# A change to a kernel

A Trainium2 kernel in raw Bass. Each change is traced through the code before it is run; then its result is given, and at the end why.

## The inputs

From the reference program:

~~~python
kernel_name = 'mk_xattn_seq_d2_seqx_r4_f9a3ee'
~~~

The reference program's inputs, by name, type and shape:

~~~text
x: float32 [128, 128, 256]
ctx_1024: float32 [128, 128, 256]
mask_1x1xSxS2_fk1: float32 [1, 1, 128, 128]
mask_Bx1x1xS2_fk0: float32 [128, 1, 1, 128]
L0_xattn_mask: float32 [256, 256]
L0_xattn_wq: float32 [128, 16, 3]
L0_xattn_wk: float32 [128, 16, 3]
L0_xattn_wv: float32 [128, 16, 3]
L0_xattn_gamma: float32 [128]
L0_xattn_beta: float32 [128]
L1_xattn_mha1_wq: float32 [256, 256]
L1_xattn_mha1_bq: float32 [256]
L1_xattn_mha1_wk: float32 [256, 256]
L1_xattn_mha1_bk: float32 [256]
L1_xattn_mha1_wv: float32 [256, 256]
L1_xattn_mha1_bv: float32 [256]
L1_xattn_mha1_wo: float32 [256, 256]
L1_xattn_mha1_bo: float32 [256]
L1_xattn_mha2_wq: float32 [256, 256]
L1_xattn_mha2_bq: float32 [256]
L1_xattn_mha2_wk: float32 [256, 256]
L1_xattn_mha2_bk: float32 [256]
L1_xattn_mha2_wv: float32 [256, 256]
L1_xattn_mha2_bv: float32 [256]
L1_xattn_mha2_wo: float32 [256, 256]
L1_xattn_mha2_bo: float32 [256]
L1_xattn_ffn_w1: float32 [256, 1024]
L1_xattn_ffn_b1: float32 [1024]
L1_xattn_ffn_w2: float32 [1024, 256]
L1_xattn_ffn_b2: float32 [256]
L1_xattn_ln1_g: float32 [256]
L1_xattn_ln1_b: float32 [256]
L1_xattn_ln2_g: float32 [256]
L1_xattn_ln2_b: float32 [256]
L1_xattn_ln3_g: float32 [256]
L1_xattn_ln3_b: float32 [256]
~~~

## The kernel

This version passes the check below. Parts that the changes do not touch are left out, as marked.

~~~python
import itertools
from contextlib import ExitStack
import concourse.bass as bass
from concourse import mybir
F32 = mybir.dt.float32
BF16 = mybir.dt.bfloat16
F32R = mybir.dt.float32r
ALU = mybir.AluOpType
ACT = mybir.ActivationFunctionType
P = 128
D = 16
TILES = 4
TOK = TILES * P
CHUNKS = 16
HI, MID, LO = range(3)
SLOTS = [(HI, HI), (HI, MID), (HI, LO), (MID, HI), (MID, MID), (LO, HI)]
STACK = len(SLOTS) * D
# ... lines 18 to 20 left out
PLANS = (
# ... lines 22 to 41 left out
    dict(
# ... lines 43 to 62 left out
        bias_slot=3,
# ... lines 64 to 87 left out
class Unit:
    def __init__(self, k, par):
        self.k, self.par = k, par
        self.u = 2 * k + par
    def plus(self, n):
        at = self.par + n
        return Unit(self.k + at // 2, at % 2)
    def number(self):
        return self.u if isinstance(self.u, int) else None
def wait(eng, sem, value):
    if isinstance(value, int) and value <= 0:
        return
    eng.wait_ge(sem, value)
# ... lines 101 to 119 left out
class WorkBanks:
# ... lines 121 to 127 left out
    def before(self, t, place):
        if t.number() is None:
            return len(self.uses) * t.u + place + self.before(Unit(1, 0), 0) - 2 * len(self.uses)
        return sum(0 <= i + off < self.n for i in range(-3, t.u + 1)
                   for p, (_, _, off, _) in enumerate(self.uses) if i < t.u or p < place)
    def number(self, u, what, step):
        place, off = self.at[what, step]
        return self.before(u.plus(-off), place)
    def free(self, u, what, step):
        place, off = self.at[what, step]
        t, place = u.plus(-off), place - 2
        while t.number() is None or t.number() >= -3:
            if place < 0:
                t, place = t.plus(-1), place + len(self.uses)
# ... lines 142 to 149 left out
def exists(unit, n):
    at = unit.number()
    return at is None or 0 <= at < n
# ... lines 153 to 158 left out
def constants(nc, top, mid, l0, io, c):
    def sb(name, shape, dt=F32):
        c[name] = top.enter_context(nc.sbuf_tensor(name, shape, dt))
        return c[name]
    def sb_mid(name, shape, dt=F32):
        c[name] = mid.enter_context(nc.sbuf_tensor(name, shape, dt))
        return c[name]
    def sb_l0(name, shape, dt=F32):
        c[name] = l0.enter_context(nc.sbuf_tensor(name, shape, dt))
        return c[name]
    L = io["x"].shape[2]
# ... lines 170 to 174 left out
    rows = {n: sb(n, [P, L]) for n in ("ln2_g", "ln2_b")}
# ... lines 176 to 183 left out
    c["weights"] = {"mha2": [carried[:, n, :, :] for n in range(4)]}
    mask1 = sb_mid("mask1", [P, P])
    mask1t = sb_mid("mask1t", [P, P])
    rows.update({n: sb_mid(n, [P, L]) for n in ("ln1_g", "ln1_b", "mha1_bo")})
# ... lines 188 to 193 stand in the diff
    c["next_w_hi"] = top.enter_context(nc.semaphore("next_w_hi"))
    c["next_w_lo"] = top.enter_context(nc.semaphore("next_w_lo"))
    c["mask2_stored"] = top.enter_context(nc.semaphore("mask2_stored"))
    rows.update({n: sb_l0(n, [P, L]) for n in ("mha2_bo", "ffn_b2")})
    conv = {n: sb_l0(f"conv_{n}", [P, 3, P]) for n in "qkv"}
# ... lines 199 to 296 left out
    def turn_bias(pe, bank):
# ... lines 298 to 301 left out
                mm = nc.tensor.matmul(bank[:, i * L:(i + 1) * L], bvw[:, 2 * i + kt, :], c["weights"][m][3][:, kt, :],
                                      start=(kt == 0), stop=(kt == 1))
        mm.then_inc(bvwo, 1)
    def add_bias(dve, bank):
# ... lines 306 to 315 left out
def attention(nc, top, scope, c, io, phase):
    conv = phase == 0
    name = ("l0", "mha1", "mha2")[phase]
    H = 8 if conv else 16
    QUADS = H // 4
    KT = 2 if conv else 1
    BU = TILES // KT
    N = io["x"].shape[0] // BU
    GROUPS = H // 8
    HALVES = 2 * GROUPS
# ... lines 326 to 329 left out
    L = io["x"].shape[2]
    KEYS = KT * P
    SH = 512 // KEYS
    SCORED = STACK + (3 if phase == 2 else 0)
    STACKED = SCORED + 3
    ONES = (2 if phase == 2 else 1) * 16
    RING = 8
    def own(n, shape, dt=F32):
        return scope.enter_context(nc.sbuf_tensor(f"{name}_{n}", shape, dt))
    shared = c["shared"] if not conv else {}
    def sb(n, shape, dt=F32):
        if n not in shared:
            shared[n] = scope.enter_context(nc.sbuf_tensor(f"{'l0' if conv else 'mha'}_{n}", shape, dt))
        return shared[n]
    signals = c["signals"][phase % 2]
    stage0, stage1 = c["signals"]
    def sem(n):
        if n not in signals:
            signals[n] = top.enter_context(nc.semaphore(f"{('even', 'odd')[phase % 2]}_{n}"))
        return signals[n]
    if conv:
        x_pad = sb("x_pad", [P, 2, BU, L + 2])
        c_pad = sb("c_pad", [P, 2, BU, L + 2])
        x_parts = [sb(f"{n}_parts", [P, 2, 2, BU, L + 2], F32R) for n in ("x", "c")]
    else:
        xin = sb("xin", [P, 2, 2, TOK])
        x_rounded = sb("x_rounded", [P, 2, 2, TOK], F32R)
    if phase == 2:
        cin = own("cin", [P, 2, TOK])
        c_odd = own("c_odd", [P, 2, 2, TOK], F32R)
    if phase == 1:
# ... lines 361 to 369 stand in the diff
        if conv:
            return (x_pad, c_pad)[n][:, par, :, :]
        return cin[:, :, :] if n else xin[:, par if phase == 1 else 0, :, :]
    def x_part(n, par, part):
# ... lines 374 to 376 left out
            return c_odd[:, part, :, :]
# ... lines 378 to 398 stand in the diff
        merged = sb("merged", [P, 2, H * D])
# ... lines 400 to 413 left out
    work, sbank, tbank, pvbank, fbank = bank[0:2], bank[2:4], bank[4:6], bank[6], bank[7]
    if phase == 1:
        work, sbank = sbank, work
    const_ready, row_ready = sem("const_ready"), sem("row_ready")
# ... lines 418 to 424 left out
    work_mm, work_out = sem("work_mm"), sem("work_out")
    mid_done = sem("mid_done")
    rest_step, split_done = sem("rest_step"), sem("split_done")
    stack_in = [[sem(f"stack_in{p}{half}") for half in range(2)] for p in range(2)]
    score_mm, score_max = sem("score_mm"), sem("score_max")
    max_step, max_split = sem("max_step"), sem("max_split")
    max_in = [sem(f"max_in{i}") for i in range(2)]
    att_mm, att_masked, att_exp, att_pv = sem("att_mm"), sem("att_masked"), sem("att_exp"), sem("att_pv")
# ... lines 433 to 459 left out
    HALF_SIDE = [(g, side) for side in range(2) for g in range(GROUPS)]
    FILLS = [(s, pair[0], (0, 1)) for s, pair in enumerate(SLOTS) if conv and pair[0] == pair[1]]
    FILLS += [(s, pair[side], (side,)) for s, pair in enumerate(SLOTS) for side in range(2)
              if not (conv and pair[0] == pair[1])]
    FILLS.sort(key=lambda fill: fill[2][-1])
    FILLED = len(FILLS) + (1 if phase == 2 else 0)
    def place(side, h):
        return 2 * h + side if conv else H * side + 2 * (h % 8) + h // 8
    def side_of(sides):
        if len(sides) == 2:
            return slice(0, 2 * H)
        return slice(sides[0], 2 * H, 2) if conv else slice(H * sides[0], H * sides[0] + H)
    def att_chunks():
        return [(j, q, kt) for j in range(TILES) for q in range(QUADS) for kt in range(KT)]
    ATT = att_chunks()
    SCO = [(j, h) for j in range(TILES) for h in range(0, H, SH)]
    assert len(ATT) == len(SCO) == CHUNKS
    plan = PLANS[phase]
    SCORE_SLOT, PV_LAG = plan["score"], plan["pv_lag"]
    SPLIT_SLOT = plan.get("split_slot")
    DVE_MASKS = [i for i in range(CHUNKS) if phase != 2 and i not in plan["pe_masks"]]
    banks = WorkBanks(plan["work"], N)
# ... lines 482 to 484 left out
    WARM_UP = 64
# ... lines 486 to 492 left out
    def splits_in(t, slot):
        return [(t.plus(off), half) for off in (0, 1) for half in range(2)
                if SCORE_SLOT[8 * half + 7] + plan["split_lag"] == slot + 16 * (1 - off)
                and exists(t.plus(off), N)]
    def finish_in(t, slot, step):
        return [(t.plus(off), j) for off in (0, -1) for j in range(TILES)
                if 4 * j + plan["steps"][step] == slot - 16 * off and exists(t.plus(off), N)]
    def vector_in(t, slot, pos, steps="dve_steps"):
        return [(t.plus(off), j, step) for off in (0, -1) for j in range(TILES) for step, at in plan[steps].items()
# ... lines 502 to 509 stand in the diff
    def turned(u, j, back=0):
        v, i = u.plus((j - back) // TILES), (j - back) % TILES
        return work_count(v, "turn_y", i) if exists(v, N) else 0
    def projected(u, i):
# ... lines 514 to 529 stand in the diff
        def load(u, n):
            if phase == 2:
                if u.number() in (0, 1):
                    sp.wait_ge(stage1["work_mm"], c["stage1_values"])
# ... lines 534 to 537 left out
                elif exists(u.plus(-1), N):
                    wait(sp, work_mm, work_count(u.plus(-1), "project", GROUPS - 1))
            if phase == 1 and u.number() in (0, 1):
                for p in range(2):
                    sp.wait_ge(stage0[f"stored{p}"], c["stage0_stored"] * (u.u + 1))
            if phase != 2 and n == 0 and exists(u.plus(-2), N):
                wait(sp, work_mm, work_count(u.plus(-2), "values", VSTEPS - 1))
            if conv:
                sp.dma_start((x_pad, c_pad)[n][:, u.par, :, 1:L + 1], (x_units, c_units)[n][u.u]).then_inc(xin_ld[u.par], 16)
# ... lines 547 to 558 stand in the diff
        def load_resid(u):
            if conv:
                wait(sp, z_done, TILES * (u.u - 1))
            else:
                wait(sp, stored[u.par], 16 * STORES * u.k)
                if phase == 2 and u.number() == 0:
                    sp.wait_ge(stage1["stored0"], 16 * STORES * (N // 2))
            sp.dma_start(resid[:, u.par, :].rearrange("p (b d) -> p b d", b=TILES),
                         res_units[u.u]).then_inc(resid_ld[u.par], 16)
        def fill_stack(u, half):
            fill_side(sp, u, half, 0)
            fill_side(sp, u, half, 1)
        def store(u):
# ... lines 572 to 576 left out
            wait(sp, work_out, turned(u, TILES - 1))
# ... lines 578 to 581 left out
                sp.dma_start(out_cols[u.u], y_t[:, 0, :]).then_inc(stored[u.par], 16)
        def start():
# ... lines 584 to 597 stand in the diff
                fill_ones(1)
            if phase == 1 and t.number() == -3:
                load(t.plus(3), 0)
                load(t.plus(4), 0)
            elif exists(t.plus(3), N) and (phase != 1 or t.number() != -2):
# ... lines 603 to 609 left out
            if conv and t.number() == 1:
                c["setup"]["store_pad"](sp)
            if conv and t.number() == -2:
                for half in range(2):
                    fill_side(sp, t.plus(2), half, 0)
            yield
            if exists(t.plus(-1), N):
                store(t.plus(-1))
            if phase == 2 and exists(t.plus(3), N) and t.number() >= 0:
# ... lines 619 to 631 stand in the diff
                for n, w in zip(("wq", "wk", "wv", "wo"), c["weights"][m]):
                    sp.dma_start(w, io[f"{m}_{n}"].rearrange("(k p) n -> p k n", p=P)).then_inc(c["weights_in"][m], 16)
# ... lines 634 to 643 stand in the diff
            if piece == 0:
                if i == 0:
                    pe.wait_ge(x_lo, u.u + 1)
                    if u.number() == 0 and phase == 1:
                        pe.wait_ge(c["next_w_lo"], len(w_parts))
                        pe.wait_ge(stage0["score_max"], c["stage0_scores"])
                    if u.number() == 0 and phase != 1:
                        pe.wait_ge(w_lo, len(weights) if conv else 1)
                    if u.number() == 0 and phase == 2:
                        pe.wait_ge(stage1["score_max"], CHUNKS * N)
# ... lines 654 to 670 left out
            if piece == pieces - 1:
                mm.then_inc(work_mm, 1)
        def value_step(u, i, bank_, piece, pieces):
# ... lines 674 to 677 left out
            for j in range(2 * piece // pieces, 2 * (piece + 1) // pieces):
# ... lines 679 to 683 left out
                else:
                    for kt in range(2):
                        for a, b in PRODUCTS:
                            mm = nc.tensor.matmul(bank_[:, j * L:(j + 1) * L], block_of(x_part(KV, u.par, b), kt)[:, 2 * i + j, :],
                                                  w_parts[2][:, a, kt, :], start=(kt, a, b) == (0, 0, 0),
                                                  stop=(kt, a, b) == (1, *PRODUCTS[-1]))
            if piece == pieces - 1:
                mm.then_inc(work_mm, 1)
        def score_step(u, i):
            j, h0 = SCO[i]
            if i % 8 == 0:
                pe.wait_ge(stack_in[u.par][i // 8], 16 * FILLED * (u.k + 1))
            if i == 0 and phase == 2 and u.number() in (0, 1):
# ... lines 697 to 709 stand in the diff
            for j in range(2):
                mm = nc.tensor.transpose(bank_[0:3 * H, j * 64:(j + 1) * 64].bitcast(BF16),
                                         upper(max_parts[:, 2 * half + j, :, :].rearrange("p a h -> p (a h)")),
                                         c["identb"][:, :])
            mm.then_inc(work_mm, 1)
        def attend_step(u, i):
            j, q, kt = ATT[i]
# ... lines 717 to 720 left out
            wait(pe, att_exp, CHUNKS * u.u + i - 1)
            key = ((j // KT) * KT + kt) * P
            masked = i in plan["pe_masks"]
            if masked:
                if u.number() == 0:
                    pe.wait_ge(c["masks_ready"], c["masks_parted"])
                for part in range(2):
                    mask = c["mask0t_parts"][:, part, kt, (j % 2) * P:(j % 2 + 1) * P]
                    nc.tensor.matmul(tbank[i % 2][:, :].rearrange("p (s l) -> p s l", s=4), c["ident_r"][:, :],
                                     mask.unsqueeze(1).to_broadcast([P, 4, P]), start=part == 0, stop=False)
# ... lines 731 to 750 stand in the diff
        def turn_heads(u, j):
            n = TILES * u.u + j
            pe.wait_ge(heads_done, n + 1)
            wait(pe, merged_done if conv else z_done, n)
            for q in range(QUADS):
                mm = nc.tensor.transpose(fbank[:, q * P:(q + 1) * P], heads_out[:, j % 2, q * P:(q + 1) * P],
# ... lines 757 to 775 left out
                    mm = nc.tensor.matmul(fbank[:, 0:L], merged_t[:, kt, :], c["weights"]["mha1"][3][:, kt, :], start=(kt == 0), stop=(kt == 1))
            mm.then_inc(out_mm, 1)
        def turn_y(u, j, bank_):
# ... lines 779 to 782 left out
            mm.then_inc(work_mm, 1)
        def slots(t):
            for slot in range(16):
# ... lines 786 to 791 left out
                for u, what, step, piece, pieces in banks.in_slot(t, slot):
# ... lines 793 to 799 stand in the diff
                        project_step(u, step, bank_, piece, pieces)
                    elif what == "values":
                        value_step(u, step, bank_, piece, pieces)
                    elif what == "max":
                        max_turn(u, step, bank_)
                    else:
                        turn_y(u, step, bank_)
# ... lines 807 to 811 left out
                for at in finish_in(t, slot, "turn"):
# ... lines 813 to 819 stand in the diff
        def project_out(u, i, bank_):
            g, side = HALF_SIDE[i]
            wait(act, split_done, projected(u, i) - 2)
            if i == 0 and phase == 2 and u.number() in (0, 1):
# ... lines 824 to 829 stand in the diff
            args = {"scale": SCALE if side == 0 else 1.0}
            if not conv:
                args["bias"] = ((c["bq"], c["bk"])[side])[name][:, g:g + 1]
            for out in (yproj[:, i % 2, :], parts[u.par][:, i, HI, :]):
# ... lines 834 to 852 stand in the diff
                wait(act, att_pv, TILES * u.u + i // 4 - 1)
            if i not in DVE_MASKS:
                act.wait_ge(att_mm, CHUNKS * u.u + i + 1)
            else:
                act.wait_ge(att_masked, len(DVE_MASKS) * u.u + DVE_MASKS.index(i) + 1)
            nc.scalar.activation(probs[:, i % RING, :], tbank[i % 2][:, :], ACT.Exp).then_inc(att_exp, 1)
        def heads_copy(u, j):
            act.wait_ge(att_pv, TILES * u.u + j + 1)
# ... lines 861 to 863 left out
        def merged_out(u, j):
            act.wait_ge(mt_mm, TILES * u.u + j + 1)
            to = merged_t_parts[:, 0, :, :] if phase == 2 else merged_t[:, :, :]
            nc.scalar.activation(to, fbank[:, 0:2 * P].rearrange("p (a s) -> p a s", a=2), ACT.Copy
                                 ).then_inc(mt_out, 1)
        def y_out(u, j, bank_):
# ... lines 870 to 879 left out
            last.then_inc(work_out, 1)
        def round_x(u):
            if conv:
                act.wait_ge(padded, u.u + 1)
            else:
                act.wait_ge(xin_ld[u.par], 16 * XIN_LOADS * (u.k + 1))
            readers = [(u.plus(-1), "project", GROUPS - 1)] if phase == 2 and exists(u.plus(-1), N) else []
            readers += [(u.plus(-2), "values", VSTEPS - 1)] if exists(u.plus(-2), N) else []
            if readers:
                act.wait_ge(work_mm, work_count(*max(readers, key=lambda at: banks.at[at[1:]][0])))
            for n in range(INPUTS):
                last = nc.scalar.activation(x_part(n, u.par, 0), raw(n, u.par), ACT.Copy)
            last.then_inc(x_hi, 1)
        def mid_part(u, i):
            act.wait_ge(rest_step, HALVES * u.u + i + 1)
            nc.scalar.activation(parts[u.par][:, i, MID, :], yproj[:, i % 2, :], ACT.Copy).then_inc(mid_done, 1)
# ... lines 896 to 900 left out
        def start():
            if conv:
                c["setup"]["load_taps"](act)
            if phase != 2:
                for n, w in enumerate(weights):
                    if conv:
# ... lines 907 to 915 stand in the diff
                    if n == 0:
                        act.wait_ge(c["weights_in"][name], 16 * 4)
                        act.wait_ge(stage1["work_mm"], c["stage1_values"])
                    nc.scalar.activation(w_parts[n][:, 0, :, :], weights[n], ACT.Copy).then_inc(w_hi, 1)
# ... lines 920 to 929 left out
                for u, what, step, piece, pieces in banks.in_slot(t, slot):
                    if piece == pieces - 1:
                        bank_ = bank_of(t, what, step)
                        act.wait_ge(work_mm, work_count(u, what, step))
# ... lines 934 to 942 stand in the diff
                    nc.scalar.activation(parts_[:, 0, :, :], c["weights"]["mha1"][n], ACT.Copy
                                         ).then_inc(c["next_w_hi"], 1)
# ... lines 945 to 953 stand in the diff
            if conv:
                c["setup"]["expand_taps"](dve, "q")
                c["setup"]["expand_taps"](dve, "k")
            if phase != 2:
                for n in range(len(weights)):
                    weight_low(n)
            if conv:
                c["setup"]["expand_taps"](dve, "v")
# ... lines 962 to 974 left out
        def max_of(u, i, piece):
            j, h0 = SCO[i]
# ... lines 977 to 982 stand in the diff
                dve.wait_ge(score_mm, CHUNKS * u.u + i + 1)
            if phase == 2:
                if piece == 0:
                    col = (h0 % 8) * GROUPS + h0 // 8
                    nc.vector.tensor_reduce(max_parts[:, j, 0, col:col + SH * GROUPS - 1:GROUPS],
# ... lines 988 to 1000 left out
        def mask_scores(u, i):
            j, q, kt = ATT[i]
            dve.wait_ge(att_mm, CHUNKS * u.u + i + 1)
# ... lines 1004 to 1011 left out
        def split_first(u, i):
            rest = yproj[:, i % 2, :]
            hi, mid, lo = (parts[u.par][:, i, part, :] for part in range(3))
            dve.wait_ge(work_out, work_count(u, "project", i))
# ... lines 1016 to 1020 left out
        def mid_part(u, i):
            dve.wait_ge(rest_step, HALVES * u.u + i + 1)
            nc.vector.tensor_copy(parts[u.par][:, i, MID, :], yproj[:, i % 2, :]).then_inc(mid_done, 1)
# ... lines 1024 to 1028 left out
        def recip(u, j):
            heads = fbank[:, 0:QUADS * P].rearrange("p (h e) -> p h e", e=32)
            dve.wait_ge(turn_mm, TILES * u.u + j + 1)
            nc.vector.reciprocal(recips[:, :].unsqueeze(2), heads[:, :, D:D + 1]).then_inc(recip_done, 1)
# ... lines 1033 to 1041 left out
        def add(u, j):
            n = TILES * u.u + j
            wait(dve, work_mm, turned(u, j, 2))
# ... lines 1045 to 1062 left out
        STEP = {"recip": recip, "merge": merge, "add": add, "stats": stats_of, "moments": moments_of,
                "epsilon": epsilon, "low": merged_low}
# ... lines 1065 to 1070 stand in the diff
                if exists(t, N) and slot in DVE_MASKS:
                    mask_scores(t, slot)
                for pos in range(3):
                    for u, j, step in vector_in(t, slot, pos):
                        STEP[step](u, j)
# ... lines 1076 to 1080 left out
                if phase == 2:
# ... lines 1082 to 1087 left out
                    if slot - 1 in P_SLOT and exists(t.plus(2), N):
                        mid_part(t.plus(2), P_SLOT.index(slot - 1))
# ... lines 1090 to 1096 stand in the diff
                    dve.wait_ge(c["next_w_hi"], n + 1)
                    nc.vector.tensor_tensor(parts_[:, 1, :, :], c["weights"]["mha1"][n], parts_[:, 0, :, :],
                                            ALU.subtract).then_inc(c["next_w_lo"], 1)
        return start, slots
    def gpsimd_program(pool):
# ... lines 1102 to 1106 left out
        def rest_of_x(u):
            pool.wait_ge(x_hi, u.u + 1)
            for n in range(2 if conv else 1):
                ins = nc.gpsimd.tensor_tensor(x_part(n, u.par, 1), raw(n, u.par), x_part(n, u.par, 0), ALU.subtract)
            ins.then_inc(x_lo, 1)
        def add_bias(u):
# ... lines 1113 to 1116 left out
        def first_rest(u, i):
            if u.number() == 1 and i == 0:
                pool.wait_ge(split_done, HALVES)
            pool.wait_ge(work_out, work_count(u, "project", i))
            rest = yproj[:, i % 2, :]
            nc.gpsimd.tensor_tensor(rest, rest, parts[u.par][:, i, HI, :], ALU.subtract).then_inc(rest_step, 1)
        def low_part(u, i):
            n = HALVES * u.u + i
            rest = yproj[:, i % 2, :]
            pool.wait_ge(mid_done, n + 1)
            nc.gpsimd.tensor_tensor(parts[u.par][:, i, LO, :], rest, parts[u.par][:, i, MID, :], ALU.subtract
                                    ).then_inc(split_done, 1)
        def split_max(u, half):
# ... lines 1130 to 1136 stand in the diff
            if j == 0:
                pool.wait_ge(resid_ld[u.par], 16 * (u.k + 1))
            wait(pool, work_mm, turned(u, j, 2))
            pool.wait_ge(merged_done, n + 1)
            nc.gpsimd.tensor_tensor(z[:, j % 2, :], merged[:, j % 2, :], resid[:, u.par, j * W:(j + 1) * W],
# ... lines 1142 to 1166 left out
            nc.gpsimd.tensor_tensor(row, row, ln_b[:, 0:W], ALU.add).then_inc(y_done, 1)
        def start():
# ... lines 1169 to 1180 stand in the diff
                for pos in range(3):
                    for u, j, step in vector_in(t, slot, pos, "pool_steps"):
                        (add if step == "add" else power)(u, j)
# ... lines 1184 to 1186 left out
                    low_part(t.plus(2), P_SLOT.index(slot - 1))
                for at in finish_in(t, slot, "normalise"):
# ... lines 1189 to 1200 stand in the diff
        c["stage1_before_last"] = banks.before(Unit(N // 2, 0), 0)
    return dict(n=N, sync=sync_program, tensor=tensor_program, scalar=scalar_program, vector=vector_program,
                gpsimd=gpsimd_program, allocate=allocate, stored=stored, all_stored=16 * STORES * (N // 2))
def run(nc, stage, before=3, started=False, ahead=None, overlap=0, ahead_starts=False, lag=0):
    n = stage["n"]
    def programs(kind, eng):
        return (stage[kind](eng), started, ahead[kind](eng) if ahead else None, overlap, ahead_starts,
                0 if kind == "tensor" else lag)
    with nc.Block() as block:
        @block.sync
        def _(sp):
            play(nc, sp, n, before, *programs("sync", sp))
            for signal in stage["stored"]:
                sp.wait_ge(signal, stage["all_stored"])
        @block.tensor
        def _(pe):
            play(nc, pe, n, before, *programs("tensor", pe))
        @block.scalar
        def _(act):
            play(nc, act, n, before, *programs("scalar", act))
        @block.vector
        def _(dve):
            play(nc, dve, n, before, *programs("vector", dve))
        @block.gpsimd
        def _(pool):
            play(nc, pool, n, before, *programs("gpsimd", pool))
def feed_forward(nc, top, c, io):
    NB, _, L = io["x"].shape
    F = io["ffn_w1"].shape[1]
    FT = F // P
    N = NB // TILES
    EPS = 1e-6
    W1_PIECES = (slice(0, 2 * P), slice(2 * P, F))
    with ExitStack() as ctx:
        def sb(n, shape, dt=F32):
            return ctx.enter_context(nc.sbuf_tensor(f"ffn_{n}", shape, dt))
        def sem(n):
            return ctx.enter_context(nc.semaphore(f"ffn_{n}"))
# ... lines 1239 to 1242 left out
        resid = sb("resid", [P, 2, TILES, L])
        rows = {n: sb(n, [P, L]) for n in ("ln3_g", "ln3_b")}
# ... lines 1245 to 1268 left out
        def _(sp):
# ... lines 1270 to 1273 left out
            def body(t):
# ... lines 1275 to 1291 left out
                if exists(t, N):
                    wait(sp, z_done, TILES * (t.u - 1))
                    sp.dma_start(resid[:, t.par, :, :], res_units[t.u]).then_inc(resid_ld[t.par], 16)
# ... lines 1295 to 1421 left out
        def _(pool):
            def body(t):
                for j in range(TILES):
# ... lines 1425 to 1433 left out
                    nc.gpsimd.tensor_tensor(row, z[:, r, :], rows["ln3_g"][:, :], ALU.mult).then_inc(scaled, 1)
                    pool.wait_ge(scaled, n + 1)
                    nc.gpsimd.tensor_tensor(row, row, rows["ln3_b"][:, :], ALU.add).then_inc(y_done, 1)
            pool.wait_ge(rows_in, 16 * 2)
            iterations(nc, pool, N, 1, 0, lambda t: body(t) if exists(t, N) else None)
def build(nc, io):
    with ExitStack() as top:
        c = {"signals": ({}, {})}
        with ExitStack() as mid:
            c["shared"] = {}
            c["banks"] = [mid.enter_context(nc.psum_tensor(f"bank{i}", [P, 512], F32)) for i in range(8)]
            with ExitStack() as l0:
# ... lines 1446 to 1455 stand in the diff
    import numpy as np
    a = {k: np.asarray(v) for k, v in inputs.items()}
# ... lines 1458 to 1479 left out
def kernel(**inputs):
# ... lines 1481 to 1487 left out
    NB, S, L = arrays["in_x"].shape
# ... lines 1489 to 1496 left out
~~~

## The check

Each version is built for the chip and then run in the instruction-level simulator with its race detector on. The run must end, and the outputs must be finite and agree with the reference within bounds. A version can fail by a data race, a semaphore race, a deadlock, NaN or inf, wrong values, a read of memory that it has not written, or a refusal by the build. The simulator fills memory that was never written with NaN and refuses most reads of bytes that still belong to an earlier tile.

## Change 1, to the kernel above

~~~diff
--- before.py
+++ after.py
@@ -188,6 +188,10 @@
     mha1_wo = sb_mid("mha1_wo", [P, 2, L])
     c["shared"].update(xin=sb_mid("mha_xin", [P, 2, 2, TOK]), x_rounded=sb_mid("mha_x_rounded", [P, 2, 2, TOK], F32R),
                        yproj=sb_mid("mha_yproj", [P, 2, TOK]), parts0=sb_mid("mha_parts0", [P, 4, 3, TOK], BF16))
+    c["kept"] = {n: sb_mid(f"kept_{n}", shape, dt) for n, shape, dt in (
+        ("stack", [P, 32, TOK], BF16), ("vals", [P, 64, D + 1], F32), ("parts1", [P, 4, 3, TOK], BF16),
+        ("junk", [P, 2, 512], BF16), ("units_row", [3, 1, TOK], BF16), ("max_parts", [P, TILES * 3 * 16], F32),
+        ("max_rows", [48, 2 * P], BF16))}
     c["mha1_parts"] = [sb_mid(f"mha1_{n}_parts", [P, 2, 2, L], F32R) for n in ("wq", "wk", "wv")]
     c["weights"]["mha1"] = [sb_l0(f"mha1_{n}", [P, 2, L])[:, :, :] for n in ("wq", "wk", "wv")] + [mha1_wo[:, :, :]]
     c["weights_in"] = {m: top.enter_context(nc.semaphore(f"{m}_weights_in")) for m in ("mha1", "mha2")}
@@ -361,9 +365,9 @@
         weights, w_parts = [], c["mha1_parts"]
     else:
         weights = [c["conv"][n][:, :, :] for n in "qk"] if conv else c["weights"]["mha2"]
-        kept = [] if conv else c["mha1_parts"]
-        w_parts = kept + [own(f"w{n}_parts", [P, 2, weights[n].shape[1], weights[n].shape[2]], F32R)
-                          for n in range(len(kept), len(weights))]
+        lent = [] if conv else c["mha1_parts"]
+        w_parts = lent + [own(f"w{n}_parts", [P, 2, weights[n].shape[1], weights[n].shape[2]], F32R)
+                          for n in range(len(lent), len(weights))]
     INPUTS = 1 if phase == 1 else 2
     KV = INPUTS - 1
     def raw(n, par):
@@ -378,21 +382,29 @@
         half = n if phase == 2 else par
         return xin[:, half, :, :].bitcast(F32R) if part else x_rounded[:, half, :, :]
     yproj = sb("yproj", [P, 2, TOK])
-    parts = [sb("parts0", [P, HALVES, 3, TOK], BF16)]
-    resid = stack = vals = junk = units_row = max_parts = max_rows = probs = heads_out = recips = None
+    kept = c["kept"]
+    parts = [kept["parts1"][:, 0:2, :, :], kept["parts1"][:, 2:4, :, :]] if conv else [
+        sb("parts0", [P, HALVES, 3, TOK], BF16), kept["parts1"]]
+    max_rows = kept["max_rows"][0:3 * H, :]
+    max_parts = kept["max_parts"][:, 0:TILES * 3 * H].rearrange("p (j a h) -> p j a h", j=TILES, a=3)
+    junk = kept["junk"]
+    if conv:
+        stack = [kept["stack"][:, 0:16, :], kept["stack"][:, 16:32, :]]
+        by_unit = kept["vals"][:, :, :].rearrange("p (u j h) d -> p u j h d", u=2, j=TILES)
+        vals = [by_unit[:, 0, :, :, :], by_unit[:, 1, :, :, :]]
+    else:
+        stack = [kept["stack"][:, :, :]]
+        vals = [kept["vals"][:, :, :].rearrange("p (j h) d -> p j h d", j=TILES)]
+    units_row = own("units_row", [3, 2, P], BF16) if phase == 2 else kept["units_row"][:, :, 0:TOK if conv else P]
+    resid = probs = heads_out = recips = None
     merged = merged_t_parts = merged_t = z = stats = moments = rstd = shift = y = y_t = None
     def allocate():
-        nonlocal resid, stack, vals, junk, units_row, max_parts, max_rows, probs, heads_out, recips
+        nonlocal resid, probs, heads_out, recips
         nonlocal merged, merged_t_parts, merged_t, z, stats, moments, rstd, shift, y, y_t
-        parts.append(sb("parts1", [P, HALVES, 3, TOK], BF16))
         resid = sb("resid", [P, 2, TILES * W])
-        stack = sb("stack", [P, 2, 2 * H, TOK], BF16)
-        vals = sb("vals", [P, 2, TILES, H, D + 1])
-        if phase != 2:
-            junk = sb("junk", [P, 2, 512], BF16)
-        units_row = own("units_row", [3, 2 if phase == 2 else 1, TOK if conv else P], BF16)
-        max_parts = sb("max_parts", [P, TILES, 3, H])
-        max_rows = sb("max_rows", [3 * H, 2 * P], BF16)
+        if not conv:
+            stack.append(sb("stack1", [P, 2 * H, TOK], BF16)[:, :, :])
+            vals.append(sb("vals1", [P, TILES, H, D + 1])[:, :, :, :])
         probs = sb("probs", [P, RING, 512])
         heads_out = sb("heads_out", [P, 2, QUADS * P])
         recips = sb("recips", [P, H])
@@ -502,8 +514,8 @@
                 if (4 * j + at[0], at[1]) == (slot - 16 * off, pos)
                 and exists(t.plus(off), N)]
     def bank_of(t, what, step):
-        if phase == 1 and what == "turn_y" and t.number() == N:
-            return tbank[step % 2]
+        if phase != 2 and what == "turn_y" and t.number() == N:
+            return tbank[0 if conv else step % 2]
         return work[banks.bank(what, step)]
     def work_count(u, what, step):
         return banks.number(u, what, step) + 1
@@ -514,16 +526,18 @@
         return HALVES * u.u + i + 1
     def fill_side(eng, u, half, side):
         tokens = slice(2 * half * P, 2 * (half + 1) * P)
+        if phase == 1 and u.number() == 0:
+            eng.wait_ge(stage0["att_mm"], c["stage0_attends"])
         if side == 0:
             wait(eng, att_mm, CHUNKS * (u.u - 2) + 8 * (half + 1) if u.number() not in (0, 1) else 0)
             if phase == 2:
-                eng.dma_start(stack[STACK:SCORED, u.par, side_of((1,)), tokens],
+                eng.dma_start(stack[u.par][STACK:SCORED, side_of((1,)), tokens],
                              mask2_units[u.u][:, tokens].unsqueeze(1).to_broadcast([3, H, 2 * P])
                              ).then_inc(stack_in[u.par][half], 16)
         wait(eng, split_done, projected(u, GROUPS * (side + 1) - 1))
         for s, part, sides in FILLS:
             if sides[-1] == side:
-                eng.dma_start(stack[s:STACK:len(SLOTS), u.par, side_of(sides), tokens],
+                eng.dma_start(stack[u.par][s:STACK:len(SLOTS), side_of(sides), tokens],
                              parts[u.par][:, GROUPS * sides[0]:GROUPS * (sides[-1] + 1), part, tokens]
                              ).then_inc(stack_in[u.par][half], 16)
     def sync_program(sp):
@@ -547,12 +561,17 @@
             else:
                 sp.dma_start(by_row(raw(n, u.par)), (xt_units, ct_units)[n][u.u]).then_inc(xin_ld[u.par], 16)
         def fill_ones(*halves):
-            sp.wait_ge(row_ready, 2 if phase == 2 else 1)
+            if phase == 1:
+                sp.wait_ge(stage0["row_ready"], 1)
+                if 0 in halves:
+                    sp.wait_ge(stage0["att_mm"], c["stage0_attends"])
+            else:
+                sp.wait_ge(row_ready, 2 if phase == 2 else 1)
             for p in halves:
                 if phase == 2:
                     sp.wait_ge(stage1["att_mm"], CHUNKS * (N - 1 + p))
                 for n, rows, side in ((0, slice(SCORED, STACKED), 1), (1, slice(STACK, SCORED), 0))[0:2 if phase == 2 else 1]:
-                    to = stack[rows, p, side_of((side,)), :]
+                    to = stack[p][rows, side_of((side,)), :]
                     if not conv:
                         to = to.rearrange("r h (b t) -> r (h b) t", t=P)
                     sp.dma_start(to, units_row[:, n, :].unsqueeze(1).to_broadcast(to.shape)).then_inc(ones_in[p], 16)
@@ -584,14 +603,14 @@
             if phase == 2:
                 sp.wait_ge(c["mask2_stored"], 16)
         def slots(t):
-            if phase == 2 and t.number() == 0:
+            if phase == 1 and t.number() == 0:
+                load_resid(t)
+            if not conv and t.number() == 0:
                 fill_stack(t.plus(1), 0)
             if exists(t.plus(1), N) and t.number() != -1:
                 fill_stack(t.plus(1), 1)
-            if phase == 1 and t.number() == -1:
-                fill_side(sp, t.plus(1), 0, 0)
-                fill_stack(t.plus(1), 1)
-                fill_ones(0, 1)
+            if phase == 1 and t.number() == 0:
+                fill_ones(1)
             if phase != 1 and t.number() == -2:
                 fill_ones(*((0,) if phase == 2 else (0, 1)))
             if phase == 2 and t.number() == -1:
@@ -619,13 +638,17 @@
                 load(t.plus(3), 0)
             if conv and exists(t.plus(1), N):
                 load_resid(t.plus(1))
-            if phase != 1 and t.number() == -2:
+            if phase == 1 and t.number() == -2:
+                fill_side(sp, t.plus(2), 0, 0)
+                fill_stack(t.plus(2), 1)
+                fill_ones(0)
+            elif t.number() == -2:
                 for side in range(2) if phase == 2 else (1,):
                     for half in range(2):
                         fill_side(sp, t.plus(2), half, side)
-            elif exists(t.plus(2), N) and t.number() != -2 and (phase != 2 or t.number() != -1):
+            elif exists(t.plus(2), N) and (conv or t.number() != -1):
                 fill_stack(t.plus(2), 0)
-            if not conv and exists(t.plus(1), N):
+            if not conv and exists(t.plus(1), N) and (phase == 2 or t.number() != -1):
                 load_resid(t.plus(1))
             if conv and t.number() in (-2, 0):
                 m = "mha1" if t.number() == -2 else "mha2"
@@ -634,10 +657,10 @@
         return start, slots
     def tensor_program(pe):
         def start():
-            if phase != 2:
+            if conv:
                 pe.wait_ge(const_ready, 1)
                 pe.wait_ge(c["pool_setup"], c["idents_ready"])
-                for n in range(WARM_UP if conv else 0):
+                for n in range(WARM_UP):
                     nc.tensor.matmul(tbank[n % 2][:, 0:P], c["identb"][:, :], c["identb"][:, :], start=True, stop=True)
         def project_step(u, i, bank_, piece, pieces):
             g, side = HALF_SIDE[i]
@@ -697,13 +720,15 @@
                 pe.wait_ge(ones_in[u.par], ONES)
             if i == 0 and phase == 2 and u.number() == 0:
                 pe.wait_ge(stage1["work_out"], c["stage1_before_last"])
+            if i == 0 and phase == 1 and u.number() == 0:
+                pe.wait_ge(stage0["work_out"], c["stage0_before_last"])
             wait(pe, score_max, CHUNKS * u.u + i - 1)
             first = (j // KT) * KT * P
             for s in range(SH):
                 h = h0 + s
                 mm = nc.tensor.matmul(sbank[i % 2][:, s * KEYS:(s + 1) * KEYS],
-                                      stack[0:SCORED, u.par, place(0, h), j * P:(j + 1) * P],
-                                      stack[0:SCORED, u.par, place(1, h), first:first + KEYS], start=True, stop=True)
+                                      stack[u.par][0:SCORED, place(0, h), j * P:(j + 1) * P],
+                                      stack[u.par][0:SCORED, place(1, h), first:first + KEYS], start=True, stop=True)
             mm.then_inc(score_mm, 1)
         def max_turn(u, half, bank_):
             pe.wait_ge(max_split, 2 * u.u + half + 1)
@@ -731,20 +756,22 @@
             for s in range(4):
                 h = 4 * q + s
                 mm = nc.tensor.matmul(tbank[i % 2][:, s * P:(s + 1) * P],
-                                      stack[0:STACKED, u.par, place(1, h), key:key + P],
-                                      stack[0:STACKED, u.par, place(0, h), j * P:(j + 1) * P],
+                                      stack[u.par][0:STACKED, place(1, h), key:key + P],
+                                      stack[u.par][0:STACKED, place(0, h), j * P:(j + 1) * P],
                                       start=not masked, stop=not masked or s == 3)
             mm.then_inc(att_mm, 1)
         def pv_tile(u, j):
             if j == 0:
                 pe.wait_ge(work_out, work_count(u, "values", VSTEPS - 1))
+            if phase == 1 and j == 0 and u.number() == 1:
+                pe.wait_ge(const_ready, 1)
             wait(pe, heads_done, TILES * u.u + j)
             pe.wait_ge(att_exp, CHUNKS * u.u + 4 * j + 4)
             for i in range(4 * j, 4 * j + 4):
                 _, q, kt = ATT[i]
                 for s in range(4):
                     mm = nc.tensor.matmul(pvbank[32 * s:32 * s + D + 1, q * P:(q + 1) * P],
-                                          vals[:, u.par, (j // KT) * KT + kt, 4 * q + s, :],
+                                          vals[u.par][:, (j // KT) * KT + kt, 4 * q + s, :],
                                           probs[:, i % RING, s * P:(s + 1) * P], start=(kt == 0),
                                           stop=(kt == KT - 1), tile_position=(0, 32 * s))
             mm.then_inc(att_pv, 1)
@@ -793,7 +820,7 @@
                     bank_ = bank_of(t, what, step)
                     if piece == 0:
                         wait(pe, work_out, banks.free(u, what, step))
-                        if phase == 1 and t.number() == N:
+                        if phase != 2 and t.number() == N:
                             pe.wait_ge(att_exp, CHUNKS * N)
                             pe.wait_ge(work_out, work_count(u, what, step) - 1)
                     if what == "project":
@@ -813,7 +840,7 @@
                     turn_heads(*at)
                 if conv and t.number() == N and slot == 8:
                     pe.wait_ge(att_exp, CHUNKS * N)
-                    c["setup"]["turn_bias"](pe, tbank[0])
+                    c["setup"]["turn_bias"](pe, tbank[1])
                 yield
         return start, slots
     def scalar_program(act):
@@ -824,6 +851,10 @@
                 act.wait_ge(stage1["split_done"], HALVES * N)
                 for half in range(2):
                     act.wait_ge(stage1[f"stack_in{u.par}{half}"], c["stage1_fills"] * N // 2)
+            if i == 0 and phase == 1 and u.number() == 1:
+                for p in range(2):
+                    for half in range(2):
+                        act.wait_ge(stage0[f"stack_in{p}{half}"], c["stage0_fills"])
             if i == 0:
                 for half in range(2):
                     wait(act, stack_in[u.par][half], 16 * FILLED * u.k)
@@ -834,19 +865,23 @@
                 last = nc.scalar.activation(out, bank_[:, :], ACT.Identity, **args)
             last.then_inc(work_out, 1)
         def value_out(u, i, bank_):
+            if i == 0 and phase == 1 and u.number() == 0:
+                act.wait_ge(stage0["att_pv"], c["stage0_products"])
             if i == 0:
                 wait(act, att_pv, TILES * (u.u - 1))
-            nc.scalar.activation(vals[:, u.par, 2 * i:2 * i + 2, :, 0:D],
+            nc.scalar.activation(vals[u.par][:, 2 * i:2 * i + 2, :, 0:D],
                                  bank_[:, 0:2 * H * D].rearrange("p (j h d) -> p j h d", j=2, d=D), ACT.Copy
                                  ).then_inc(work_out, 1)
         def max_rows_out(u, half, bank_):
             if half == 1:
                 act.wait_ge(max_in[0], 16 * (u.u + 1))
             else:
+                if phase == 1 and u.number() == 0:
+                    act.wait_ge(stage0["max_in1"], c["stage0_max_in"])
                 wait(act, max_in[1], 16 * u.u)
             nc.scalar.activation(max_rows[:, :], bank_[0:3 * H, 0:P].bitcast(BF16), ACT.Copy).then_inc(work_out, 1)
             act.wait_ge(work_out, work_count(u, "max", half))
-            act.dma_start(stack[SCORED:STACKED, u.par, side_of((0,)), 2 * half * P:2 * (half + 1) * P], max_rows[:, :]
+            act.dma_start(stack[u.par][SCORED:STACKED, side_of((0,)), 2 * half * P:2 * (half + 1) * P], max_rows[:, :]
                           ).then_inc(max_in[half], 16)
         def exp_step(u, i):
             if i % 4 == 0:
@@ -907,9 +942,6 @@
                         act.wait_ge(c["expanded"], 3 * (n + 1) + 1)
                     nc.scalar.activation(w_parts[n][:, 0, :, :], w, ACT.Copy).then_inc(w_hi, 1)
         def slots(t):
-            if phase == 1 and t.number() == -1:
-                fill_side(act, t.plus(1), 0, 1)
-                round_x(t.plus(2))
             for slot in range(16):
                 if phase == 2 and (t.number(), slot) in WEIGHT_HI:
                     n = WEIGHT_HI[t.number(), slot]
@@ -934,9 +966,11 @@
                         {"project": project_out, "values": value_out, "max": max_rows_out, "turn_y": y_out}[what](u, step, bank_)
                 if phase != 2 and slot - 1 in P_SLOT and exists(t.plus(2), N) and t.number() != -2:
                     mid_part(t.plus(2), P_SLOT.index(slot - 1))
-                if slot == SPLIT_SLOT and exists(t.plus(3), N) and (phase != 1 or t.number() != -2):
+                if slot == SPLIT_SLOT and exists(t.plus(3), N):
                     round_x(t.plus(3))
                 yield
+            if phase == 1 and t.number() == -2:
+                fill_side(act, t.plus(2), 0, 1)
             if conv and t.number() == -1:
                 act.wait_ge(c["weights_in"]["mha1"], 16 * 4)
                 for n, parts_ in enumerate(c["mha1_parts"]):
@@ -945,9 +979,11 @@
         return start, slots
     def vector_program(dve):
         def start():
-            if phase != 2:
+            if phase == 1:
+                return
+            if conv:
                 nc.vector.memset(pvbank[:, :], 0.0).then_inc(max_step, 1)
-                nc.vector.memset(vals[:, :, :, :, D:D + 1], 1.0).then_inc(const_ready, 1)
+                nc.vector.memset(kept["vals"][:, :, D:D + 1], 1.0).then_inc(const_ready, 1)
             nc.vector.memset(units_row[:, 0, :], -1.0).then_inc(row_ready, 1)
             if phase == 2:
                 nc.vector.memset(units_row[:, 1, :], 1.0).then_inc(row_ready, 1)
@@ -977,6 +1013,8 @@
             if conv and u.number() == 0 and i == 0 and piece == 0:
                 dve.wait_ge(c["masks_ready"], c["masks_scaled"])
             if piece == 0:
+                if i % 8 == 0 and phase == 1 and u.number() == 0:
+                    dve.wait_ge(stage0["work_mm"], c["stage0_max_turned"][i // 8])
                 if i % 8 == 0 and exists(u.plus(-1), N):
                     dve.wait_ge(work_mm, work_count(u.plus(-1), "max", i // 8))
                 wait(dve, score_max, CHUNKS * u.u + i - 1)
@@ -1065,6 +1103,8 @@
         def slots(t):
             if t.number() == -3 and phase != 2:
                 return
+            if phase == 1 and t.number() == 0:
+                nc.vector.memset(vals[1][:, :, :, D:D + 1], 1.0).then_inc(const_ready, 1)
             if conv and t.number() == -1:
                 c["setup"]["prepare_late"](dve)
             for slot in range(16):
@@ -1090,7 +1130,7 @@
                     if slot == SPLIT_SLOT and exists(t.plus(3), N) and t.number() != -3:
                         rest_of_c(t.plus(3))
                 if conv and t.number() == N and slot == 11:
-                    c["setup"]["add_bias"](dve, tbank[0])
+                    c["setup"]["add_bias"](dve, tbank[1])
                 yield
             if conv and t.number() == -1:
                 for n, parts_ in enumerate(c["mha1_parts"]):
@@ -1130,7 +1170,7 @@
             m, rest, lo = (max_parts[:, 2 * half:2 * half + 2, part, :] for part in range(3))
             pool.wait_ge(score_max, CHUNKS * u.u + 8 * half + 8)
             nc.gpsimd.tensor_tensor(rest, m, m.bitcast(BF16)[:, :, 1::2], ALU.subtract).then_inc(max_step, 1)
-            pool.wait_ge(max_step, 2 * u.u + half + (1 if phase == 2 else 2))
+            pool.wait_ge(max_step, 2 * u.u + half + (2 if conv else 1))
             nc.gpsimd.tensor_tensor(lo, rest, rest.bitcast(BF16)[:, :, 1::2], ALU.subtract).then_inc(max_split, 1)
         def add(u, j):
             n = TILES * u.u + j
@@ -1169,12 +1209,11 @@
             if conv:
                 c["setup"]["make_ident"](pool)
         def slots(t):
-            if phase == 1 and t.number() == -1:
+            if phase == 1 and t.number() == 0:
                 for s in c["signals"][0].values():
                     pool.sem_clear(s)
-                rest_of_x(t.plus(2))
             for slot in range(16):
-                if phase == 1 and slot == plan["bias_slot"] and exists(t, N):
+                if phase == 1 and slot == (7 if t.number() == 0 else plan["bias_slot"]) and exists(t, N):
                     add_bias(t)
                 for at in splits_in(t, slot):
                     split_max(*at)
@@ -1189,12 +1228,16 @@
                     affine(*at)
                 if conv and slot == SPLIT_SLOT - 1 and exists(t.plus(3), N):
                     pad_edges(t.plus(3))
-                if slot == SPLIT_SLOT and exists(t.plus(3), N) and (phase != 1 or t.number() != -2):
+                if slot == SPLIT_SLOT and exists(t.plus(3), N):
                     rest_of_x(t.plus(3))
                 yield
         return start, slots
     if conv:
         c["stage0_stored"], c["stage0_scores"] = 16 * STORES, CHUNKS * N
+        c["stage0_attends"], c["stage0_products"] = CHUNKS * N, TILES * N
+        c["stage0_fills"], c["stage0_max_in"] = 16 * FILLED * N // 2, 16 * N
+        c["stage0_before_last"] = banks.before(Unit(N // 2, 0), 0)
+        c["stage0_max_turned"] = [work_count(Unit(N // 2 - 1, 1), "max", half) for half in range(2)]
     if phase == 1:
         c["stage1_values"] = work_count(Unit(N // 2 - 1, 1), "values", VSTEPS - 1)
         c["stage1_fills"] = 16 * FILLED
@@ -1446,10 +1489,10 @@
                 constants(nc, top, mid, l0, io, c)
                 first = attention(nc, top, l0, c, io, 0)
                 second = attention(nc, top, mid, c, io, 1)
-                run(nc, first, ahead=second, overlap=2, lag=3)
+                run(nc, first, ahead=second, overlap=3, ahead_starts=True)
             second["allocate"]()
             third = attention(nc, top, mid, c, io, 2)
-            run(nc, second, before=1, ahead=third, overlap=3, ahead_starts=True)
+            run(nc, second, before=0, started=True, ahead=third, overlap=3, ahead_starts=True)
             run(nc, third, before=0, started=True)
         feed_forward(nc, top, c, io)
 def _laid_out(inputs):
~~~

### Trace

1. Hunks in order.
 - `constants`: adds `c["kept"]` in the `mid` scope (stack, vals, parts1, junk, units_row, max_parts, max_rows).
 - Weights: `kept` renamed `lent`.
 - Buffers: both stages now view the kept memory; `allocate` adds `stack1` and `vals1`.
 - `bank_of`: stage 0's last `turn_y` goes to `tbank[0]`; the bias turn moves to `tbank[1]`.
 - `fill_side`, `fill_ones`: index `stack[par]`, add stage 0 waits.
 - SP slots: reordered; phase 1 fills move to t=-2, and `fill_ones(1)` goes to t=0.
 - PE: start becomes conv-only; waits on `stage0["work_out"]` and `const_ready` added.
 - ACT: waits on stage 0 `stack_in`, `att_pv`, `max_in1`; `round_x` special case dropped.
 - DVE: phase 1 start is empty; `vals[1]` memset at t=0; `max_turned` wait.
 - Pool: `max_step` offset; `sem_clear` moves to t=0.
 - Constants `stage0_*`; `run` overlap becomes 3, second run `before=0, started=True`.

2. Space. Kept bytes per partition: stack 32·512·2 = 32768, vals 64·17·4 = 4352, parts1 4·3·512·2 = 12288, junk 2048, units_row 1024, max_parts 768, max_rows 512. Stage 0 formerly owned a stack of 2·16·512·2 = 32768, parts of 2·6144 = 12288 and the same small ones. Stages 1 and 2 formerly had 65536 of stack, now 32768 + 32768. Growth is small; no total is taken here.

3. Views. Conv stack is planes 0:16 and 16:32, and `place` reaches 2·7+1 = 15. In mha `place` reaches 31, within 32. Vals: 2·4·8 = 64 and 4·16 = 64. Parts1: HALVES is 2 for conv, giving 0:2 and 2:4; 4 for mha. Max_rows: 3·16 = 48. All of them fit.

4. Ones in vals. `nc.vector.memset(kept["vals"][:, :, D:D + 1], 1.0)` covers all 64 rows, and `value_out` writes only `0:D`, so stage 1 unit 0 finds ones under its own view. For unit 1, the memset at t=0 increments `const_ready`, and `pv_tile` waits on it when `u.number() == 1`. Stage 2 inherits both. Closed.

5. Can stage 1 unit 0 overwrite the stage 0 stack while it is read? `eng.wait_ge(stage0["att_mm"], c["stage0_attends"])` demands all CHUNKS·N attends, and the last attend of the last unit comes after its scores. Max rows are written by ACT's DMA for `stack[0]`, after unit 0's own scores. Closed. Parts1 for unit 1: ACT waits for each of the four `stack_in` to reach 16·FILLED·N/2, the full count; partial DMA counts do not satisfy it. Closed.

6. Last-unit banks. Stage 0 `turn_y` at t=N all use `tbank[0]`; PE waits `att_exp` for all chunks and `work_count - 1` of `work_out`, so each turn follows the prior evacuation. The bias moves to `tbank[1]` on both PE and DVE. The work banks are released to stage 1's scores, which use them as `sbank`, behind `stage0_before_last`. Closed as far as the lines show.

7. Loads at t=-1. `load` waits for `stored{p}` only for units 0 and 1, yet t=-1 now sits in the first block and lines 603 to 609 presumably load unit 2. Is stage 0's store of units 4 and 5 seen? That depends on N and on left-out lines; with many units the reuse of `y_t` orders it. It stays possible, not shown.

8. Which stage 0 waits run after the clear? The clear is
 `if phase == 1 and t.number() == 0: for s in c["signals"][0].values(): pool.sem_clear(s)`.
 The second `run` has `before=0, started=True`, so t=0 is its first step. The clears are Pool's first printed work in that block. `signals[0]` holds every name stage 0 created through `sem`, `row_ready` among them: `const_ready, row_ready = sem("const_ready"), sem("row_ready")`.
 - `fill_side` for unit 0: called at t=-2, before the block ends.
 - `score_step` unit 0 and `max_of` unit 0: their stage 0 waits at t=-1, given that the scores that hold them precede t=u.
 - `project_out` unit 1: projected before `fill_stack(1)`, so by t=-1.
 - `value_out` unit 0: before the first products at t=0; its slot is in the left-out plan.
 These are consistent with a clear at t=0.

9. `fill_ones` is next. SP at t=0 of phase 1 runs `load_resid(t)`, `fill_stack(t.plus(1), 0)`, `fill_stack(t.plus(1), 1)`, then
 `if phase == 1 and t.number() == 0: fill_ones(1)`.
 Inside, with halves = (1,):
 `sp.wait_ge(stage0["row_ready"], 1)` runs unconditionally; only the `att_mm` wait is guarded by `if 0 in halves`. So SP waits on a stage 0 semaphore in the very step in which Pool clears it.

10. Does anything order the two? Pool's clear is gated by no SP signal in the printed lines, and SP's wait by none of Pool's clears. The values: stage 0's DVE start increments `row_ready` once, to 1. Pool clears it to 0 as one of the first entries of the dict. SP before that wait issues a residual load and two `fill_stack` calls; phase 1 has 12 fills per half, so 24 DMAs. At roughly 50 ns of dispatch each, by the Trainium skill's DMA page, SP reaches the wait more than a microsecond in, long after the clear.

11. Could a later increment meet it? Phase 1's `start` on DVE now returns at once, and would use the odd set anyway. Phase 2 shares the even set and increments `row_ready` in its DVE start. If that start is placed with the overlap at the end of stage 1, it lies behind unit 1. Unit 1's `score_step` or attends need `ones_in[1]`, whose DMA is the one behind SP's blocked wait. PE stops on `pe.wait_ge(ones_in[u.par], ONES)` where that wait runs, ACT and DVE stop behind PE, and the increment never comes. Where the ahead start falls is in the left-out `play`; were it at the head of the block, Pool's clear would be unordered with DVE's increment, a different fault.

12. The first `fill_ones(0)` at t=-2 is sound: `row_ready` is 1 and not yet cleared. ACT's `fill_side` at the end of t=-2 waits for all attends while PE still needs exps through chunk 14; those exps come within ACT's sixteen slots if `exp_step` is in its own step, and that line is left out.

13. Weighing. The certain fault is step 9: a wait for 1 on a semaphore that another engine resets to 0 at the same step without order. On the likely schedule the clear wins, SP waits for ever, and everything behind unit 1's ones row stops. Should the wait win, the same place is reported as a semaphore race. Step 7 is a weaker possibility that would be met earlier as a data race. The forecast is a hang, with a semaphore race next.

Verdict before the run: it deadlocks (chance of passing: 6 in 100).

### Result

The version deadlocked.

~~~text
DeadlockException: Deadlock detected!
simulate(): machine quiescent with 18 timeline(s) still parked — deadlock:
  core 0 I-40293: parked on SemWait { wait: SyncWait { sync_type: semaphore, id: 115, ant_name: Some("even_row_ready"), wait_mode: sem_ge_imm, wait_value: Some(1), wait_reg: None }, receive_overhead_ns: 0 }
  core 0 I-41824: parked on SemWait { wait: SyncWait { sync_type: semaphore, id: 169, ant_name: Some("odd_ones_in1"), wait_mode: sem_ge_imm, wait_value: Some(16), wait_reg: None }, receive_overhead_ns: 12 }
  core 0 I-53265: parked on SemWait { wait: SyncWait { sync_type: semaphore, id: 171, ant_name: Some("odd_xin_ld1"), wait_mode: sem_ge_imm, wait_value: Some(32), wait_reg: None }, receive_overhead_ns: 4 }
  core 0 I-57185: parked on SemWait { wait: SyncWait { sync_type: semaphore, id: 196, ant_name: Some("odd_att_mm"), wait_mode: sem_ge_imm, wait_value: Some(17), wait_reg: None }, receive_overhead_ns: 7 }
  core 0 I-62843: parked on SemWait { wait: SyncWait { sync_type: semaphore, id: 178, ant_name: Some("odd_x_hi"), wait_mode: sem_ge_imm, wait_value: Some(4), wait_reg: None }, receive_overhead_ns: 35 }
[cut]
~~~

## Trying a fix

Step 9 found it: `even_row_ready`, wait value 1, is the wait in `fill_ones(1)`, lost to Pool's clear. `odd_ones_in1` at 16 is unit 1's missing DMA. The wait belongs only to `fill_ones(0)`, where SP already orders the row for later reads.

~~~diff
--- before.py
+++ after.py
@@ -563,6 +563,6 @@
         def fill_ones(*halves):
             if phase == 1:
-                sp.wait_ge(stage0["row_ready"], 1)
                 if 0 in halves:
+                    sp.wait_ge(stage0["row_ready"], 1)
                     sp.wait_ge(stage0["att_mm"], c["stage0_attends"])
             else:
~~~

SP sees `row_ready` at 1 in `fill_ones(0)` at t=-2, before the clear, and nothing rewrites the kept row meanwhile, so `fill_ones(1)` needs no wait of its own. The `odd_att_mm` wait for 17 shows unit 0's sixteen attends finished, which speaks against another cleared wait there. No count or space changes. The risk is a fault hidden in later units or in the handover to phase 2, since the run stopped at unit 1. Chance of passing: 77 in 100.

The patched version passed the check.

The pass confirms the cause, and the patch removes the fault: SP keeps the first `row_ready` wait, and nothing is given up. The patched version was not run on a chip. One inference was loose: "shows unit 0's sixteen attends finished" reads a target, not a count. Still, the engine parked at 17 had already passed its waits for unit 0's sixteen chunks, so the inference holds. No other hunk of the change was tested alone.

## Why change 1 failed

The deciding rule comes from the code: a wait issued after its semaphore is cleared, with no later increment reachable, never passes. An engine that has passed the wait once keeps that order for its later instructions. Before the change, phase 1 waited on its own `row_ready`, which this clear does not touch, in one call `fill_ones(0, 1)`. The Trainium skill's page on debugging hangs lists unsatisfiable waits as a cause, so a chip would likely hang too (not run).

The trace in hindsight. The forecast was right, by the right cause. Steps 9 and 10 decided it: the unguarded `row_ready` wait against the t=0 clear, with the residual load and 24 fill DMAs ahead of it. The message agrees with step 11's `ones_in` stop.

Step 2 is false in "the same small ones": stage 0's former `max_parts` took 4·3·8·4 = 384 bytes per partition, and the kept one takes 768. Nothing turned on it.

Step 11 is false in "ACT and DVE stop behind PE" as far as ACT goes. The `ones_in` wait printed in `score_step` stands under `phase == 2`; the phase 1 wait that the message shows is in left-out lines. The park on `odd_xin_ld1` at 32 matches ACT's `round_x` for unit 3, whose load SP issues only after the blocked `fill_ones(1)`. ACT therefore likely stops behind SP directly, and Pool's `odd_x_hi` at 4 waits behind ACT. The park on `odd_att_mm` at 17 is likely DVE's, behind PE, as the step says.

Step 12 is false in "PE still needs exps through chunk 14": `wait(pe, att_exp, CHUNKS * u.u + i - 1)` at i=15 needs 14 exps of that unit, chunks 0 to 13.

Steps 6, 7, 8, 11 and 12 lean partly on left-out lines (`play`, the plans, loads). Step 7's possible race stands in lines the patched version keeps, and that version passed, so the check found no such fault there. The same pass settles the banks of step 6 for the simulator.

To carry over. When semaphores of an earlier stage are cleared for reuse and the clear or the work around it is moved, list every wait for that stage's counts which each engine issues from the step of the clear on, and test the guard for each call's arguments. Each such wait must be ordered before the clear, or dropped where its engine already has the order that it gives (here SP has already passed it), or its semaphore left out of the clear.
